# Feed-forward layer norm: gather the token-shifted row into one SBUF buffer, with full-width statistics and normalisation on one engine

A Trainium2 kernel in raw Bass, reviewed for correctness before it was run.

## The reference

~~~python
import numpy as np
import jax
import jax.numpy as jnp
def _softmax(x, axis=-1):
    return jax.nn.softmax(x, axis=axis)
def _gelu(x):
    return jax.nn.gelu(x, approximate=True)
def _silu(x):
    return jax.nn.silu(x)
def _sigmoid(x):
    return jax.nn.sigmoid(x)
def _layernorm(x, axis=-1, eps=1e-05):
    m = jnp.mean(x, axis=axis, keepdims=True)
    v = jnp.var(x, axis=axis, keepdims=True)
    return (x - m) / jnp.sqrt(v + eps)
def _scatter_add(tgt, idx, src, axis=0):
    return tgt.at[idx].add(src)
def _segment_sum(src, seg, n):
    return jax.ops.segment_sum(src, seg, n)
kernel_name = 'mk_adaln_d1_jaxref_r8_37ece9'
def setup_inputs(seed: int=0):
    np.random.seed(seed)
    _w = jnp.asarray
    def _L0_attn_setup():
        import jax, jax.numpy as jnp
        import numpy as np
        INFTY_APPROX = 1e+30
        ROTARY_BASE = 10000.0
        D_HEAD = 128
        def rope(x, base=ROTARY_BASE):
            *_, length, width = x.shape
            half = width // 2
            positions = jnp.arange(length)[:, None].astype(jnp.float32)
            ang_freqs = jnp.power(base, -jnp.arange(half) / half)[None, :]
            radians = positions * ang_freqs
            cos = jnp.cos(radians).astype(x.dtype)[None, None]
            sin = jnp.sin(radians).astype(x.dtype)[None, None]
            even, odd = jnp.split(x, 2, axis=-1)
            return jnp.concatenate([even * cos - odd * sin, even * sin + odd * cos], axis=-1)
        key = jax.random.key(seed)
        ks = jax.random.split(key, 5)
        B, T, M, H, D = (2, 256, 128, 8, D_HEAD)
        x = jax.random.normal(ks[0], (B, T, M), dtype=jnp.float32)
        scale = M ** (-0.5)
        wq = jax.random.normal(ks[1], (M, H, D), dtype=jnp.float32) * scale
        wk = jax.random.normal(ks[2], (M, H, D), dtype=jnp.float32) * scale
        wv = jax.random.normal(ks[3], (M, H, D), dtype=jnp.float32) * scale
        wo = jax.random.normal(ks[4], (H, D, M), dtype=jnp.float32) * scale
        return {'x': x, 'wq': wq, 'wk': wk, 'wv': wv, 'wo': wo}
    _L0_attn_in = _L0_attn_setup()
    def _L0_ffn_setup():
        import jax, jax.numpy as jnp
        import numpy as np
        DIM = 128
        DEPTH = 6
        HEADS = 16
        DIM_HEAD = 64
        WINDOW = 32
        INNER = HEADS * DIM_HEAD
        DIM_INNER = int(DIM * 4 * 2 / 3)
        QK_SCALE = 8.0
        def shift_tokens(t):
            a, s = jnp.split(t, 2, -1)
            s = jnp.pad(s, ((0, 0), (1, 0), (0, 0)))[:, :-1]
            return jnp.concatenate([a, s], -1)
        def l2norm(t):
            return t / jnp.maximum(jnp.linalg.norm(t, axis=-1, keepdims=True), 1e-12)
        def rotate_half(x):
            x1, x2 = jnp.split(x, 2, -1)
            return jnp.concatenate([-x2, x1], -1)
        def rotary_tables(n):
            half = jnp.arange(0, DIM_HEAD, 2, dtype=jnp.float32)
            inv_freq = 1.0 / 10000.0 ** (half / DIM_HEAD)
            t = jnp.arange(n, dtype=jnp.float32)
            freqs = t[:, None] * inv_freq[None, :]
            freqs = jnp.concatenate([freqs, freqs], -1)
            base_scale = (half + 0.4 * DIM_HEAD) / (1.4 * DIM_HEAD)
            power = (t - n // 2) / (WINDOW // 2)
            scale = base_scale[None, :] ** power[:, None]
            scale = jnp.concatenate([scale, scale], -1)
            return (freqs, scale)
        def local_attention(q, k, v):
            b, h, n, d = q.shape
            w = WINDOW
            nw = n // w
            bq = q.reshape(b, h, nw, w, d)
            bk = k.reshape(b, h, nw, w, d)
            bv = v.reshape(b, h, nw, w, d)
            def look(t):
                p = jnp.pad(t, ((0, 0), (0, 0), (1, 0), (0, 0), (0, 0)))
                return jnp.concatenate([p[:, :, :nw], p[:, :, 1:]], axis=3)
            bk2, bv2 = (look(bk), look(bv))
            seq = jnp.arange(n).reshape(nw, w)
            seq_p = jnp.pad(seq, ((1, 0), (0, 0)), constant_values=-1)
            jt = jnp.concatenate([seq_p[:nw], seq_p[1:]], axis=1)
            it = seq[:, :, None]
            jb = jt[:, None, :]
            mask = (it < jb) | (it > jb + w) | (jb == -1)
            sim = jnp.einsum('bhwie,bhwje->bhwij', bq, bk2) * QK_SCALE
            sim = jnp.where(mask, -jnp.finfo(sim.dtype).max, sim)
            attn = jax.nn.softmax(sim, -1)
            out = jnp.einsum('bhwij,bhwje->bhwie', attn, bv2)
            return out.reshape(b, h, n, d)
        def attn_layer(x, Wqkv, qs, ksc, Wo):
            b, n, _ = x.shape
            qkv = x @ Wqkv
            q, k, v = jnp.split(qkv, 3, -1)
            sh = lambda t: t.reshape(b, n, HEADS, DIM_HEAD).transpose(0, 2, 1, 3)
            q, k, v = (sh(q), sh(k), sh(v))
            q = l2norm(q) * qs
            k = l2norm(k) * ksc
            freqs, scale = rotary_tables(n)
            cos, sin = (jnp.cos(freqs), jnp.sin(freqs))
            q = q * cos * scale + rotate_half(q) * sin * scale
            inv = 1.0 / scale
            k = k * cos * inv + rotate_half(k) * sin * inv
            out = local_attention(q, k, v)
            out = out.transpose(0, 2, 1, 3).reshape(b, n, INNER)
            return out @ Wo
        def ffn_layer(x, g, bln, W1, b1, W2, b2):
            mu = x.mean(-1, keepdims=True)
            var = ((x - mu) ** 2).mean(-1, keepdims=True)
            xn = (x - mu) / jnp.sqrt(var + 1e-05) * g + bln
            hg = xn @ W1 + b1
            a, gate = jnp.split(hg, 2, -1)
            return a * jax.nn.gelu(gate, approximate=False) @ W2 + b2
        key = jax.random.key(seed)
        ks = jax.random.split(key, 8)
        B, N = (2, 256)
        init = lambda k, shape: jax.random.normal(k, shape, jnp.float32) * 0.02
        return {'x': jax.random.normal(ks[0], (B, N, DIM), jnp.float32), 'Wqkv': init(ks[1], (DEPTH, DIM, 3 * INNER)), 'q_scale': jnp.ones((DEPTH, DIM_HEAD), jnp.float32), 'k_scale': jnp.ones((DEPTH, DIM_HEAD), jnp.float32), 'Wo': init(ks[2], (DEPTH, INNER, DIM)), 'ln_g': jnp.ones((DEPTH, DIM), jnp.float32), 'ln_b': jnp.zeros((DEPTH, DIM), jnp.float32), 'W1': init(ks[3], (DEPTH, DIM, 2 * DIM_INNER)), 'b1': jnp.zeros((DEPTH, 2 * DIM_INNER), jnp.float32), 'W2': init(ks[4], (DEPTH, DIM_INNER, DIM)), 'b2': jnp.zeros((DEPTH, DIM), jnp.float32)}
    _L0_ffn_in = _L0_ffn_setup()
    _L0_c = _w((lambda *s: np.random.randn(*s).astype(np.float32) * 0.05)(8, 128))
    _L0_wmod = _w((lambda *s: np.random.randn(*s).astype(np.float32) * 0.05)(128, 6 * 128) * 128 ** (-0.5))
    _d = {'L0_attn_x': _L0_attn_in['x'], 'L0_attn_wq': _L0_attn_in['wq'], 'L0_attn_wk': _L0_attn_in['wk'], 'L0_attn_wv': _L0_attn_in['wv'], 'L0_attn_wo': _L0_attn_in['wo'], 'L0_ffn_Wqkv': _L0_ffn_in['Wqkv'], 'L0_ffn_q_scale': _L0_ffn_in['q_scale'], 'L0_ffn_k_scale': _L0_ffn_in['k_scale'], 'L0_ffn_Wo': _L0_ffn_in['Wo'], 'L0_ffn_ln_g': _L0_ffn_in['ln_g'], 'L0_ffn_ln_b': _L0_ffn_in['ln_b'], 'L0_ffn_W1': _L0_ffn_in['W1'], 'L0_ffn_b1': _L0_ffn_in['b1'], 'L0_ffn_W2': _L0_ffn_in['W2'], 'L0_ffn_b2': _L0_ffn_in['b2'], 'L0_c': _L0_c, 'L0_wmod': _L0_wmod}
    _x0 = _d['L0_attn_x']
    _d['L0_attn_x'] = jax.random.normal(jax.random.fold_in(jax.random.key(seed), 1), (8, 256, 128), dtype=_x0.dtype)
    del _x0
    return _d
def reference(L0_attn_x, L0_attn_wq, L0_attn_wk, L0_attn_wv, L0_attn_wo, L0_ffn_Wqkv, L0_ffn_q_scale, L0_ffn_k_scale, L0_ffn_Wo, L0_ffn_ln_g, L0_ffn_ln_b, L0_ffn_W1, L0_ffn_b1, L0_ffn_W2, L0_ffn_b2, L0_c, L0_wmod):
    def _L0_attn_ref(x, wq, wk, wv, wo):
        import jax, jax.numpy as jnp
        import numpy as np
        INFTY_APPROX = 1e+30
        ROTARY_BASE = 10000.0
        D_HEAD = 128
        def rope(x, base=ROTARY_BASE):
            *_, length, width = x.shape
            half = width // 2
            positions = jnp.arange(length)[:, None].astype(jnp.float32)
            ang_freqs = jnp.power(base, -jnp.arange(half) / half)[None, :]
            radians = positions * ang_freqs
            cos = jnp.cos(radians).astype(x.dtype)[None, None]
            sin = jnp.sin(radians).astype(x.dtype)[None, None]
            even, odd = jnp.split(x, 2, axis=-1)
            return jnp.concatenate([even * cos - odd * sin, even * sin + odd * cos], axis=-1)
        B, T, M = x.shape
        q = jnp.einsum('bim,mhd->bhid', x, wq)
        k = jnp.einsum('bim,mhd->bhid', x, wk)
        v = jnp.einsum('bim,mhd->bhid', x, wv)
        q = rope(q)
        k = rope(k)
        s = jnp.einsum('bhid,bhjd->bhij', q, k) / jnp.asarray(D_HEAD, q.dtype)
        i = jnp.arange(T)[:, None]
        j = jnp.arange(T)[None, :]
        mask = (i < j)[None, None]
        s = s - jnp.asarray(INFTY_APPROX, s.dtype) * mask
        p = jax.nn.softmax(s, axis=-1)
        o = jnp.einsum('bhij,bhjd->bhid', p, v)
        return jnp.einsum('bhid,hdm->bim', o, wo)
    def _L0_ffn_ref(x, Wqkv, q_scale, k_scale, Wo, ln_g, ln_b, W1, b1, W2, b2):
        import jax, jax.numpy as jnp
        import numpy as np
        DIM = 128
        DEPTH = 6
        HEADS = 16
        DIM_HEAD = 64
        WINDOW = 32
        INNER = HEADS * DIM_HEAD
        DIM_INNER = int(DIM * 4 * 2 / 3)
        QK_SCALE = 8.0
        def shift_tokens(t):
            a, s = jnp.split(t, 2, -1)
            s = jnp.pad(s, ((0, 0), (1, 0), (0, 0)))[:, :-1]
            return jnp.concatenate([a, s], -1)
        def l2norm(t):
            return t / jnp.maximum(jnp.linalg.norm(t, axis=-1, keepdims=True), 1e-12)
        def rotate_half(x):
            x1, x2 = jnp.split(x, 2, -1)
            return jnp.concatenate([-x2, x1], -1)
        def rotary_tables(n):
            half = jnp.arange(0, DIM_HEAD, 2, dtype=jnp.float32)
            inv_freq = 1.0 / 10000.0 ** (half / DIM_HEAD)
            t = jnp.arange(n, dtype=jnp.float32)
            freqs = t[:, None] * inv_freq[None, :]
            freqs = jnp.concatenate([freqs, freqs], -1)
            base_scale = (half + 0.4 * DIM_HEAD) / (1.4 * DIM_HEAD)
            power = (t - n // 2) / (WINDOW // 2)
            scale = base_scale[None, :] ** power[:, None]
            scale = jnp.concatenate([scale, scale], -1)
            return (freqs, scale)
        def local_attention(q, k, v):
            b, h, n, d = q.shape
            w = WINDOW
            nw = n // w
            bq = q.reshape(b, h, nw, w, d)
            bk = k.reshape(b, h, nw, w, d)
            bv = v.reshape(b, h, nw, w, d)
            def look(t):
                p = jnp.pad(t, ((0, 0), (0, 0), (1, 0), (0, 0), (0, 0)))
                return jnp.concatenate([p[:, :, :nw], p[:, :, 1:]], axis=3)
            bk2, bv2 = (look(bk), look(bv))
            seq = jnp.arange(n).reshape(nw, w)
            seq_p = jnp.pad(seq, ((1, 0), (0, 0)), constant_values=-1)
            jt = jnp.concatenate([seq_p[:nw], seq_p[1:]], axis=1)
            it = seq[:, :, None]
            jb = jt[:, None, :]
            mask = (it < jb) | (it > jb + w) | (jb == -1)
            sim = jnp.einsum('bhwie,bhwje->bhwij', bq, bk2) * QK_SCALE
            sim = jnp.where(mask, -jnp.finfo(sim.dtype).max, sim)
            attn = jax.nn.softmax(sim, -1)
            out = jnp.einsum('bhwij,bhwje->bhwie', attn, bv2)
            return out.reshape(b, h, n, d)
        def attn_layer(x, Wqkv, qs, ksc, Wo):
            b, n, _ = x.shape
            qkv = x @ Wqkv
            q, k, v = jnp.split(qkv, 3, -1)
            sh = lambda t: t.reshape(b, n, HEADS, DIM_HEAD).transpose(0, 2, 1, 3)
            q, k, v = (sh(q), sh(k), sh(v))
            q = l2norm(q) * qs
            k = l2norm(k) * ksc
            freqs, scale = rotary_tables(n)
            cos, sin = (jnp.cos(freqs), jnp.sin(freqs))
            q = q * cos * scale + rotate_half(q) * sin * scale
            inv = 1.0 / scale
            k = k * cos * inv + rotate_half(k) * sin * inv
            out = local_attention(q, k, v)
            out = out.transpose(0, 2, 1, 3).reshape(b, n, INNER)
            return out @ Wo
        def ffn_layer(x, g, bln, W1, b1, W2, b2):
            mu = x.mean(-1, keepdims=True)
            var = ((x - mu) ** 2).mean(-1, keepdims=True)
            xn = (x - mu) / jnp.sqrt(var + 1e-05) * g + bln
            hg = xn @ W1 + b1
            a, gate = jnp.split(hg, 2, -1)
            return a * jax.nn.gelu(gate, approximate=False) @ W2 + b2
        for i in range(DEPTH):
            x = attn_layer(shift_tokens(x), Wqkv[i], q_scale[i], k_scale[i], Wo[i]) + x
            x = ffn_layer(shift_tokens(x), ln_g[i], ln_b[i], W1[i], b1[i], W2[i], b2[i]) + x
        return x
    x = L0_attn_x
    mod = (_silu(L0_c) @ L0_wmod).reshape(L0_c.shape[0], 6, 1, -1)
    sa, ca, ga, sb, cb, gb = (mod[:, 0], mod[:, 1], mod[:, 2], mod[:, 3], mod[:, 4], mod[:, 5])
    ga = (2 * (ga >= 0) - 1) * jnp.maximum(jnp.abs(ga), 0.25)
    gb = (2 * (gb >= 0) - 1) * jnp.maximum(jnp.abs(gb), 0.25)
    h = _layernorm(x, axis=-1) * (1 + ca) + sa
    x = x + ga * _L0_attn_ref(h, L0_attn_wq, L0_attn_wk, L0_attn_wv, L0_attn_wo)
    h = _layernorm(x, axis=-1) * (1 + cb) + sb
    x = x + gb * _L0_ffn_ref(h, L0_ffn_Wqkv, L0_ffn_q_scale, L0_ffn_k_scale, L0_ffn_Wo, L0_ffn_ln_g, L0_ffn_ln_b, L0_ffn_W1, L0_ffn_b1, L0_ffn_W2, L0_ffn_b2)
    return x
_drawn_inputs = setup_inputs
def setup_inputs(seed=0):
    import zlib
    import numpy as np
    out = dict(_drawn_inputs(seed))
    spreads = {'L0_ffn_q_scale': (1.0, 0.6),
     'L0_ffn_k_scale': (1.0, 0.6),
     'L0_ffn_ln_g': (1.0, 0.6),
     'L0_ffn_ln_b': (0.0, 0.8),
     'L0_ffn_b1': (0.0, 0.8),
     'L0_ffn_b2': (0.0, 0.662)}
    factors = {'L0_attn_wq': 6.164, 'L0_attn_wk': 6.152, 'L0_ffn_W1': 7.452, 'L0_ffn_W2': 7.314}
    for name, (base, spread) in spreads.items():
        noise = np.random.default_rng([zlib.crc32(name.encode()), seed]).standard_normal(out[name].shape)
        drawn = base * np.exp(spread * noise) if base else spread * noise
        out[name] = jnp.asarray(drawn.astype(out[name].dtype))
    for name, factor in factors.items():
        out[name] = (out[name] * factor).astype(out[name].dtype)
    return out
~~~

## The kernel before

This version passed the check below.

Parts that the change does not touch are left out, as marked.

~~~python
from contextlib import ExitStack
import numpy as np
import concourse.bass as bass
from concourse import mybir
F32 = mybir.dt.float32
BF16 = mybir.dt.bfloat16
ACT = mybir.ActivationFunctionType
ALU = mybir.AluOpType
AX = mybir.AxisListType
P = 128
B, T, M = 8, 256, 128
NT = T // P
CH = 512
INNER = 1024
GROUPS = INNER // CH
DEPTH, HB, DB, WIN = 6, 16, 64, 32
NW = T // WIN
HA, DA = 8, 128
F = int(M * 4 * 2 / 3)
FCH = [min(P, F - n) for n in range(0, F, P)]
half = M // 2
FT = CH // P
FP = B * NT // FT
NEG = -1.0e30
QK = GROUPS * NT * 2
NCH = GROUPS * NT * 3
UNITS = 4
PAIRS = HB // 2
EPS = 1e-5
NEWTON = 3
RSQRT = 3 + 3 * NEWTON
I32 = mybir.dt.int32
FNORM = 4 + 3 * NEWTON
NORM = 4 + 3 * NEWTON
# ... lines 35 to 39 left out
def done(eng, ev, it, k=0):
# ... lines 41 to 43 left out
    eng.wait_ge(ev.sem, v)
def settle(eng, ev):
    eng.sem_inc(ev.sem, 1)
def free(eng, ev, it, k, ring):
    done(eng, ev, it, k - ring)
def build(nc, x, wq, wk, wv, wo, Wqkv, q_scale, k_scale, Wo, ln_g, ln_b, W1, b1, W2, b2, c, wmod,
          eye_in, masks_in, ropeA_in, ropeB_in, out):
    with ExitStack() as ctx:
        def sb(name, shape, dt=F32):
            return ctx.enter_context(nc.sbuf_tensor(name, shape, dt))
        def ev(name, per, credit=0, step=1):
            e = Ev(ctx.enter_context(nc.semaphore(name)), per, credit, step)
# ... lines 56 to 79 left out
        x1 = sb("x1", [P, B * NT, M])
        xr = sb("xr", [P, B * NT, M])
        gb = sb("gb", [P, B, M])
        wm = sb("wm", [P, 6 * M])
# ... lines 84 to 87 left out
        gate = sb("gate", [P, 2, M])
        ga = sb("ga", [P, 2, M])
        stat = sb("stat", [P, NT, 6])
        mv = sb("mv", [P, NT, 2])
        rstd = sb("rstd", [P, NT])
        var = sb("var", [P, NT])
        nt = sb("nt", [P, 2, 32])
        ln = sb("ln", [P, NT, M])
        hm = sb("hm", [P, NT, M])
        xcur = sb("xcur", [P, NT, M])
        hT = sb("hT", [P, T])
        xsT = sb("xsT", [P, T])
        raw = sb("raw", [P, 2, CH])
        sq = sb("sq", [P, 2, CH])
        ra = sb("ra", [P, 4, CH])
        rb = sb("rb", [P, 2, CH])
        qn = sb("qn", [P, 4, CH])
        ss = sb("ss", [P, 4, 8])
        sx = sb("sx", [P, 32])
        rs = sb("rs", [P, 4, 8])
        v = [sb(f"v{g}", [P, NT, CH]) for g in range(GROUPS)]
        vs = [sb(f"vs{g}", [P, NT, CH]) for g in range(GROUPS)]
        qT = [sb(f"qT{g}", [P, 4, T]) for g in range(GROUPS)]
        qd = [sb(f"qd{g}", [P, 4, NW, 2 * WIN]) for g in range(GROUPS)]
        kT = [sb(f"kT{g}", [P, 4, WIN + T]) for g in range(GROUPS)]
        dif = sb("dif", [P, 2, CH])
        pr = sb("pr", [P, 2, CH])
        mx = sb("mx", [P, 2, 8])
        sm = sb("sm", [P, 2, 8])
        rl = sb("rl", [P, 2, 8])
        pt = sb("pt", [P, 2, 4, 2, 2, 2 * WIN])
        ptA = sb("ptA", [P, 2, 3 * P])
        oT = sb("oT", [P, PAIRS, T])
        fst = sb("fst", [P, FT, 2, 6])
        fmv = sb("fmv", [P, FT, 2])
        frs = sb("frs", [P, FT])
        fnt = sb("fnt", [P, 3, FT])
        fln = qn[:, 0, :].rearrange("p (t m) -> p t m", t=FT)
        xnT = qn[:, 1, :]
        gel = rb
        fxa = raw[:, 0, 0:FT * half].rearrange("p (t m) -> p t m", t=FT)
        gT = ra
        yo = sb("yo", [P, NT, M])
        def bank(name):
            return ctx.enter_context(nc.psum_tensor(name, [P, CH], F32))
        pQ = [bank("pQ0"), bank("pQ1")]
        pT = bank("pT")
        pS = [bank("pS0"), bank("pS1")]
        pP = bank("pP")
        pO = bank("pO")
        pM = bank("pM")
        pV = [pO, pM]
        e_const = ev("e_const", 1, step=16 * 11)
        e_set = ev("e_set", 1)
        e_hold = ev("e_hold", 1)
        e_bar = ev("e_bar", 1)
        a_cT = ev("a_cT", 1)
        a_e = ev("a_e", 1)
        a_si = ev("a_si", 3)
        a_cb = ev("a_cb", 1)
        a_mo = ev("a_mo", 1)
        a_mc = ev("a_mc", 1)
        a_g = ev("a_g", 5)
        a_st = ev("a_st", 4)
        a_h = ev("a_h", 3)
        a_hT = ev("a_hT", 1)
        a_hc = ev("a_hc", 1)
        a_pj = ev("a_pj", NCH, NCH)
        a_ev = ev("a_ev", NCH, 2)
        a_ab = ev("a_ab", QK, 2)
        a_qn = ev("a_qn", QK, 2)
        a_tr = ev("a_tr", QK, 4)
        a_tc = ev("a_tc", QK, 1)
        a_S = ev("a_S", HA, HA)
# ... lines 162 to 173 left out
        a_str = ev("a_str", RSQRT)
        a_s2r = ev("a_s2r", RSQRT)
        a_x = ev("a_x", 2)
        e_wq = ev("e_wq", 1, step=16 * 8)
        e_w1 = ev("e_w1", 1, step=16 * 13)
        b_rp = ev("b_rp", 1)
        b_xc = ev("b_xc", 1)
        b_xt = ev("b_xt", 1, 1)
        b_xs = ev("b_xs", 1)
        b_pj = ev("b_pj", NCH, NCH)
        b_ev = ev("b_ev", NCH, 2)
        b_ss = ev("b_ss", QK)
        b_rs = ev("b_rs", GROUPS * NORM)
        b_ab = ev("b_ab", QK, 2)
        b_ad = ev("b_ad", QK, 2)
        b_qn = ev("b_qn", QK, 4)
        b_tr = ev("b_tr", QK, 4)
        b_tc = ev("b_tc", QK, 1)
        b_vs = [ev(f"b_vs{g}", 1, step=16 * 2) for g in range(GROUPS)]
        b_S = ev("b_S", UNITS, UNITS)
        b_mx = ev("b_mx", UNITS)
        b_sub = ev("b_sub", UNITS, 2)
        b_ex = ev("b_ex", UNITS, 2)
        b_sm = ev("b_sm", UNITS)
        b_rl = ev("b_rl", UNITS)
        b_pn = ev("b_pn", UNITS)
        b_pt = ev("b_pt", UNITS, 2)
        b_pc = ev("b_pc", UNITS, 1)
        b_pv = ev("b_pv", PAIRS, PAIRS)
        b_oc = ev("b_oc", PAIRS, 2)
        b_wo = ev("b_wo", 1, 1)
        b_wx = ev("b_wx", 1, 2)
        f_sh = ev("f_sh", 1)
        f_cp = ev("f_cp", 1)
        f_st = ev("f_st", 2)
        f_rs = ev("f_rs", FNORM, 0)
        f_la = ev("f_la", 1, 1)
        f_ls = ev("f_ls", 1, 1)
        f_xb = ev("f_xb", 1)
        f_lt = ev("f_lt", 1, 1)
        f_xn = ev("f_xn", 1, 1)
        f_h = ev("f_h", 3, 3)
        f_ge = ev("f_ge", 3)
        f_G = ev("f_G", 3, 3)
        f_y = ev("f_y", 3, 3)
        f_x = ev("f_x", 1, 1)
        o_m = ev("o_m", 3)
        o_out = ev("o_out", 1, step=16)
        block = ctx.enter_context(nc.Block())
        def barrier(eng, n):
            eng.drain().then_inc(e_bar.sem, 1)
            eng.wait_ge(e_bar.sem, (n + 1) * 4)
            settle(eng, e_hold)
        def rsqrt(e, evt, it, n, y, x_, h, t):
            k = [n * RSQRT]
            def then(i):
                i.then_inc(evt.sem, 1)
                done(e, evt, it, k[0])
                k[0] += 1
            then(e.tensor_scalar(t.bitcast(I32), x_.bitcast(I32), 1, None, ALU.arith_shift_right))
            then(e.tensor_scalar(y.bitcast(I32), t.bitcast(I32), -1.0, float(0x5F3759DF), ALU.mult, ALU.add))
            then(e.tensor_scalar(h, x_, -0.5, None, ALU.mult))
            for _ in range(NEWTON):
                then(e.tensor_tensor(t, y, y, ALU.mult))
                then(e.tensor_tensor(t, t, h, ALU.mult))
                then(e.scalar_tensor_tensor(y, t, 1.5, y, ALU.add, ALU.mult))
        def chunk(c):
            return c // 6, (c % 6) // 3, c % 3
        def a_front(en, e, b):
            if en == "dve":
                done(e, a_si, 0, 2)
                if not (isinstance(b, int) and b == 0):
                    done(e, a_mo, b - 1)
                e.tensor_copy(cb[:, :], cT[:, 3, bass.ds(b, 1)].to_broadcast([P, P])).then_inc(a_cb.sem, 1)
                xin = x0[:, bass.ds(b * NT, NT), :]
                settle(e, e_hold)
                for t in range(NT):
                    i = e.bn_stats(stat[:, t, :], xin[:, t, :])
                i.then_inc(a_st.sem, 1)
                done(e, a_st, b, 0)
                settle(e, e_hold)
                for t in range(NT):
                    i = e.bn_aggr(mv[:, t, :], stat[:, t, :])
                i.then_inc(a_st.sem, 1)
                done(e, a_st, b, 1)
# ... lines 259 to 261 left out
                for t in range(NT):
                    i = e.tensor_scalar(ln[:, t, :], xin[:, t, :], mv[:, t, 0:1], rstd[:, t:t + 1],
                                        ALU.subtract, ALU.mult)
                i.then_inc(a_st.sem, 1)
                done(e, a_mc, b)
# ... lines 267 to 281 left out
                done(e, a_g, b, 4)
                e.tensor_copy(gb[:, bass.ds(b, 1), :], gate[:, 1:2, :]).then_inc(a_h.sem, 1)
            if en == "pe":
                done(e, a_cb, b)
                free(e, a_ev, b, 1, 2)
                for n in range(2):
                    i = e.matmul(pQ[n][:, 0:3 * M], cb[:, :], wm[:, n * 3 * M:(n + 1) * 3 * M],
                                 start=True, stop=True)
                i.then_inc(a_mo.sem, 1)
                done(e, a_h, b, 1)
                for t in range(NT):
                    i = e.transpose(pM[:, t * M:(t + 1) * M], hm[:, t, :], ident)
                i.then_inc(a_hT.sem, 1)
            if en == "act":
# ... lines 296 to 298 left out
                for n in range(2):
                    i = e.copy(mod[:, 3 * n:3 * n + 3, :], pQ[n][:, 0:3 * M])
                i.then_inc(a_mc.sem, 1)
                done(e, a_hT, b)
                free(e, a_pj, b, 11, NCH)
                e.copy(hT[:, :], pM[:, 0:T]).then_inc(a_hc.sem, 1)
        def a_chunk(en, e, b, c_):
            g, t, kind = chunk(c_)
            j = g * 4 + t * 2 + kind
            if en == "pe":
# ... lines 309 to 312 left out
                e.matmul(pQ[c_ % 2][:, :], hT[:, t * P:(t + 1) * P], wqkvA[:, kind, g * CH:(g + 1) * CH],
                         start=True, stop=True).then_inc(a_pj.sem, 1)
            if en == "act":
                done(e, a_pj, b, c_)
                if kind == 2:
                    free(e, a_pv, b, 4 * g + 3, HA)
                    e.copy(v[g][:, t, :], pQ[c_ % 2][:, :]).then_inc(a_ev.sem, 1)
                else:
                    free(e, a_ab, b, j, 2)
                    e.copy(raw[:, j % 2, :], pQ[c_ % 2][:, :]).then_inc(a_ev.sem, 1)
            if en == "dve" and kind < 2:
                done(e, a_ev, b, c_)
                r = raw[:, j % 2, :].rearrange("p (h s d) -> p h s d", s=2, d=DA // 2)
                shape = [P, 4, 2, DA // 2]
                cos, sin = (ropeA[:, t:t + 1, n, :].rearrange("p o (s d) -> p o s d", s=2).to_broadcast(shape)
# ... lines 328 to 336 left out
        def a_turn(en, e, b, j):
# ... lines 338 to 344 left out
            if en == "act":
                done(e, a_tr, b, j)
                free(e, a_S, b, 4 * g + 3, HA)
                dst = kT[g][:, :, WIN + t * P:WIN + (t + 1) * P] if isk else qT[g][:, :, t * P:(t + 1) * P]
                e.copy(dst, pT[:, :].rearrange("p (h q) -> p h q", h=4)).then_inc(a_tc.sem, 1)
        def a_scores(en, e, b, h):
            g, s = h // 4, h % 2
            rows = ((0, P), (P, 3 * P))
            if en == "pe":
                done(e, a_tc, b, 4 * g + 3)
                free(e, a_ex, b, h, 2)
                e.matmul(pS[s][:, 0:3 * P], ident16[:, :], maskA[:, :], start=True, stop=False,
                         skip_group_check=True)
                for t, (lo, hi) in enumerate(rows):
                    i = e.matmul(pS[s][:, lo:hi], qT[g][:, h % 4, t * P:(t + 1) * P],
                                 kT[g][:, h % 4, WIN:WIN + (t + 1) * P], start=False, stop=True,
                                 skip_group_check=True)
                i.then_inc(a_S.sem, 1)
            if en == "dve":
                done(e, a_S, b, h)
                for t, (lo, hi) in enumerate(rows):
# ... lines 366 to 376 left out
        def a_norm(en, e, b, h):
            s = h % 2
            if en == "dve":
                done(e, a_ex, b, h)
                e.reciprocal(rl[:, s, 0:2], sm[:, s, 0:2]).then_inc(a_rl.sem, 1)
# ... lines 382 to 385 left out
        def a_values(en, e, b, h):
# ... lines 387 to 400 left out
            if en == "act":
                done(e, a_pt, b, h)
                free(e, a_pv, b, h, 2)
                e.copy(ptA[:, s, :], pP[:, 0:3 * P]).then_inc(a_pc.sem, 1)
                done(e, a_pv, b, h)
                if h == 0:
                    free(e, a_wo, b, 0, 1)
                e.copy(oT[:, h, :], pO[:, 0:T]).then_inc(a_oc.sem, 1)
        def a_out(en, e, b):
            if en == "pe":
                done(e, a_oc, b, HA - 1)
                done(e, a_hc, b)
                for t in range(NT):
                    for h in range(HA):
                        i = e.matmul(pM[:, t * M:(t + 1) * M], oT[:, h, t * P:(t + 1) * P], woA[:, h, :],
                                     start=(h == 0), stop=(h == HA - 1))
                i.then_inc(a_wo.sem, 1)
            if en == "dve":
                done(e, a_wo, b)
                xi, xo = x0[:, bass.ds(b * NT, NT), :], x1[:, bass.ds(b * NT, NT), :]
                e.tensor_tensor(yo[:, :, :], pM[:, 0:T].rearrange("p (t m) -> p t m", t=NT),
                                gate[:, 0:1, :].to_broadcast([P, NT, M]), ALU.mult).then_inc(a_y.sem, 1)
                done(e, a_y, b, 0)
# ... lines 424 to 472 left out
        def xt_copy(e, it, b):
            free(e, b_xt, it, 0, 1)
            settle(e, e_hold)
            e.tensor_copy(xcur[:, :, :], xr[:, bass.ds(b * NT, NT), :]).then_inc(b_xc.sem, 1)
        def xt_turn(e, it):
            done(e, b_xc, it)
# ... lines 479 to 482 left out
        def xt_shift(e, it):
            done(e, b_xt, it)
            free(e, b_pj, it, NCH - 1, NCH)
            e.copy(xsT[0:64, :], pM[0:64, 0:T])
            e.copy(xsT[64:P, 1:T], pM[64:P, 0:T - 1]).then_inc(b_xs.sem, 1)
        def proj(e, it, c_):
            g, t, kind = chunk(c_)
# ... lines 490 to 492 left out
            e.matmul(pQ[c_ % 2][:, :], xsT[:, t * P:(t + 1) * P], wqkvB[:, kind, g * CH:(g + 1) * CH],
                     start=True, stop=True).then_inc(b_pj.sem, 1)
        def evacuate(e, it, c_):
            g, t, kind = chunk(c_)
            j = g * 4 + t * 2 + kind
            done(e, b_pj, it, c_)
            if kind == 2:
                free(e, b_pv, it, 4 * g + 3, PAIRS)
                e.copy(v[g][:, t, :], pQ[c_ % 2][:, :]).then_inc(b_ev.sem, 1)
            else:
                free(e, b_ab, it, j, 2)
# ... lines 504 to 567 left out
        def turn_copy(e, it, j):
# ... lines 569 to 575 left out
            else:
                for s in range(2):
                    i = e.copy(qd[g][64 * s:64 * s + 64, :, 4 * t:4 * t + 4, WIN * s:WIN * s + WIN],
                               pT[64 * s:64 * s + 64, :].rearrange("p (h w q) -> p h w q", h=4, w=4))
                i.then_inc(b_tc.sem, 1)
        def scores(e, it, u):
            g, s = u // 2, u % 2
            done(e, b_tc, it, 4 * g + 3)
            free(e, b_sub, it, u, 2)
            e.matmul(pS[s][:, :], ident16[:, :], maskB[:, :], start=True, stop=False, skip_group_check=True)
            for p2 in range(2):
                for w in range(NW):
                    lo = p2 * 256 + (w // 2) * 64
                    i = e.matmul(pS[s][64 * (w % 2):64 * (w % 2) + 64, lo:lo + 64],
                                 qd[g][:, 2 * (u % 2) + p2, w, :],
                                 kT[g][:, 2 * (u % 2) + p2, WIN * w:WIN * w + 2 * WIN],
                                 start=False, stop=True, skip_group_check=True)
            i.then_inc(b_S.sem, 1)
        def less_max(e, it, u):
# ... lines 595 to 600 left out
            e.tensor_tensor(dif[:, s, :].rearrange("p (n k) -> p n k", k=64), sc,
                            mx[:, s, :].unsqueeze(2).to_broadcast([P, 8, 64]), ALU.subtract)\
             .then_inc(b_sub.sem, 1)
        def exponent(e, it, u):
# ... lines 605 to 627 left out
        def copy_p(e, it, u):
# ... lines 629 to 632 left out
            for h in range(2):
                i = e.copy(dst[64 * h:64 * h + 64, :, h, :], src[64 * h:64 * h + 64, :, :])
            i.then_inc(b_pc.sem, 1)
        def values(e, it, k, first=False, nxt=True):
            u, g, p2, pair = k // 2, k // 4, k % 2, k % 4
            if p2 == 0:
# ... lines 639 to 648 left out
            for t in range(NT):
                for par in range(2):
                    i = e.matmul(o[:, t, :, par, :], (v if par else vs)[g][:, t, pair * P:(pair + 1) * P],
                                 pt[:, u % 2, 2 * p2 + t, par, :, :], start=(t == 0 and par == 0), stop=True,
                                 skip_group_check=True)
            i.then_inc(b_pv.sem, 1)
        def copy_o(e, it, k):
# ... lines 656 to 659 left out
            for h in range(2):
                i = e.copy(oT[64 * h:64 * h + 64, k, :].rearrange("p (w q) -> p w q", q=WIN),
                           o[64 * h:64 * h + 64, :, h, :])
            i.then_inc(b_oc.sem, 1)
# ... lines 664 to 670 left out
        def out_add(e, it, b):
            done(e, b_wo, it)
            xd = xr[:, bass.ds(b * NT, NT), :]
            e.tensor_tensor(xd, pO[:, 0:T].rearrange("p (t m) -> p t m", t=NT), xd, ALU.add)\
             .then_inc(b_wx.sem, 1)
        def move_values(e, it, g):
            done(e, b_ev, it, g * 6 + 5)
            settle(e, e_hold)
            free(e, b_pv, it, 4 * g + 3, PAIRS)
            settle(e, e_hold)
            e.dma_start(vs[g][WIN:P, :, :], v[g][0:P - WIN, :, :]).then_inc(b_vs[g].sem, 16)
            e.dma_start(vs[g][0:WIN, 1, :], v[g][P - WIN:P, 0, :]).then_inc(b_vs[g].sem, 16)
        def slot(en, e, it, b, g, F_, K_, L_, first=False, nxt=False):
            ib, gb_ = (it, g - 1) if g else (it - 1, GROUPS - 1)
            il, gl = it - 1, g
            c0, j0 = 6 * g, 4 * g
# ... lines 687 to 689 left out
            F = lambda f, *a: steps.append((F_, f, a))
            K = lambda f, *a: steps.append((K_, f, a))
            L = lambda f, *a: steps.append((L_, f, a))
# ... lines 693 to 715 left out
            if en == "act":
# ... lines 717 to 735 left out
                K(copy_o, ib, k0 + 1)
            if en == "dve":
                F(rotate, it, j0)
                F(rotate, it, j0 + 1)
# ... lines 740 to 756 left out
                for j in range(4):
                    F(normalise, it, j0 + j)
            if en == "pool":
                F(rotate_add, it, j0)
                F(rotate_add, it, j0 + 1)
                F(rotate_add, it, j0 + 2)
                K(soft_norm, ib, u0)
                F(rotate_add, it, j0 + 3)
                K(soft_norm, ib, u0 + 1)
                if nxt:
                    F(xt_copy, it + 1, b + 1)
            for on, f, a in steps:
                if on:
                    f(e, *a)
        def b_pass(en, e, l, b, first=False, last=False):
            it = l * B + b
            slot(en, e, it, b, 0, True, not first, not first)
            slot(en, e, it, b, 1, True, True, not first, first, not last)
        def b_attention(en, e, l):
            if en == "pool":
                xt_copy(e, l * B, 0)
            if en == "pe":
                xt_turn(e, l * B)
            if en == "act":
                xt_shift(e, l * B)
            b_pass(en, e, l, 0, first=True)
            with e.Fori(1, B - 1) as b:
                b_pass(en, e, l, b)
            b_pass(en, e, l, B - 1, last=True)
            slot(en, e, (l + 1) * B, B, 0, False, True, True)
            slot(en, e, (l + 1) * B, B, 1, False, False, True)
        tiles = lambda f: bass.ds(f * FT, FT)
        def l_shift(e, it, f):
            free(e, f_ls, it, 0, 1)
            e.matmul(pM[:, 0:FT * half], down, xr[:, tiles(f), half:M], start=True, stop=False,
                     skip_group_check=True)
            o = pM[:, 0:FT * half].rearrange("p (b t m) -> p b t m", t=NT, m=half)
            e.matmul(o[:, :, 1, :], wrap, xr[:, tiles(f), half:M].rearrange("p (b t) m -> p b t m", t=NT)[:, :, 0, :],
                     start=False, stop=True, skip_group_check=True).then_inc(f_sh.sem, 1)
        def l_copy(e, it, f):
            free(e, f_la, it, 0, 1)
            settle(e, e_hold)
            e.tensor_copy(fxa, xr[:, tiles(f), 0:half]).then_inc(f_cp.sem, 1)
        def l_stats(e, it, f):
            for t in range(FT):
                e.bn_stats(fst[:, t, 0, :], xr[:, bass.ds(f * FT + t, 1), 0:half].rearrange("p o m -> p (o m)"))
            done(e, f_sh, it)
            settle(e, e_hold)
            for t in range(FT):
                i = e.bn_stats(fst[:, t, 1, :], pM[:, t * half:(t + 1) * half])
            i.then_inc(f_st.sem, 1)
            done(e, f_st, it, 0)
            settle(e, e_hold)
            for t in range(FT):
                i = e.bn_aggr(fmv[:, t, :], fst[:, t, :, :])
            i.then_inc(f_st.sem, 1)
        def l_chain(e, it):
            t, h, x_ = (fnt[:, n, :] for n in range(3))
            y = frs[:, :]
            k = [0]
            def then(i):
                i.then_inc(f_rs.sem, 1)
                k[0] += 1
            def before():
                done(e, f_rs, it, k[0] - 1)
            done(e, f_st, it, 1)
            then(e.tensor_scalar(x_, fmv[:, :, 1], EPS, None, ALU.add))
            yield
            before()
            then(e.tensor_scalar(t.bitcast(I32), x_.bitcast(I32), 1, None, ALU.arith_shift_right))
            yield
            before()
            free(e, f_la, it, 0, 1)
            then(e.tensor_scalar(y.bitcast(I32), t.bitcast(I32), -1.0, float(0x5F3759DF), ALU.mult, ALU.add))
            then(e.tensor_scalar(h, x_, -0.5, None, ALU.mult))
            yield
            for _ in range(NEWTON):
                before()
                then(e.tensor_tensor(t, y, y, ALU.mult))
                yield
                before()
                then(e.tensor_tensor(t, t, h, ALU.mult))
                yield
                before()
                then(e.scalar_tensor_tensor(y, t, 1.5, y, ALU.add, ALU.mult))
                yield
        def l_norm(e, it, f, dve):
            done(e, f_rs, it, FNORM - 1)
            settle(e, e_hold)
            done(e, f_cp, it)
            settle(e, e_hold)
            free(e, f_lt, it, 0, 1)
            settle(e, e_hold)
            for t in range(FT):
                if dve:
                    i = e.tensor_scalar(fln[:, t, half:M], pM[:, t * half:(t + 1) * half],
                                        fmv[:, t, 0:1], frs[:, t:t + 1], ALU.subtract, ALU.mult)
                else:
                    i = e.tensor_scalar(fln[:, t, 0:half], fxa[:, t, :],
                                        fmv[:, t, 0:1], frs[:, t:t + 1], ALU.subtract, ALU.mult)
            i.then_inc((f_ls if dve else f_la).sem, 1)
        def l_bias(e, it, f):
            done(e, f_la, it)
            settle(e, e_hold)
            xd = xr[:, tiles(f), :]
            e.tensor_tensor(xd, xd, b2b[:, :, :].to_broadcast([P, FT, M]), ALU.add).then_inc(f_xb.sem, 1)
        def l_turn(e, it):
            done(e, f_la, it)
            done(e, f_ls, it)
            free(e, f_xn, it, 0, 1)
            for t in range(FT):
                i = e.transpose(pT[:, t * P:(t + 1) * P], fln[:, t, :], ident)
            i.then_inc(f_lt.sem, 1)
        def l_scale(e, it):
            done(e, f_lt, it)
            free(e, f_h, it, 2, 3)
            e.tensor_scalar(xnT, pT[:, :], lng[:, 0:1], lnb[:, 0:1], ALU.mult, ALU.add)\
             .then_inc(f_xn.sem, 1)
        def m_hidden(e, it, n):
            k = FCH[n]
            if n == 0:
                done(e, f_xn, it)
            done(e, f_G, it, (-1, -2, 0)[n])
            for h, bk in ((1, pS), (0, pQ)):
                i = e.matmul(bk[n % 2][0:k, :], w1[:, h * F + n * P:h * F + n * P + k], xnT,
                             start=True, stop=True)
            i.then_inc(f_h.sem, 1)
        def m_gelu(e, it, n):
            k = FCH[n]
            done(e, f_h, it, n)
            done(e, f_G, it, n - 2 if n else -1)
            e.activation(gel[0:k, n % 2, :], pS[n % 2][0:k, :], ACT.Gelu, bias=b1c[0:k, 1, n:n + 1])\
             .then_inc(f_ge.sem, 1)
        def m_gate(e, it, n):
            k = FCH[n]
            done(e, f_ge, it, n)
            free(e, f_y, it, n, 3)
            e.scalar_tensor_tensor(gT[0:k, n, :], pQ[n % 2][0:k, :], b1c[0:k, 0, n:n + 1], gel[0:k, n % 2, :],
                                   ALU.add, ALU.mult).then_inc(f_G.sem, 1)
        def m_out(e, it, n):
            k = FCH[n]
            done(e, f_G, it, n)
            if n == 0:
                free(e, f_x, it, 0, 1)
            for t in range(FT):
                i = e.matmul(pO[:, t * P:(t + 1) * P], gT[0:k, n, t * P:(t + 1) * P], w2[0:k, n, :],
                             start=(n == 0 and t == 0), stop=(n == 2), skip_group_check=True)
            i.then_inc(f_y.sem, 1)
        def m_add(e, it, f):
            done(e, f_xb, it)
            done(e, f_y, it, 2)
            xd = xr[:, tiles(f), :]
            e.tensor_tensor(xd, pO[:, :].rearrange("p (t m) -> p t m", t=FT), xd, ALU.add).then_inc(f_x.sem, 1)
        def f_slot(en, e, it, f, M_, L_):
            steps = []
            m = lambda fn, *a: steps.append((M_, fn, a))
            n_ = lambda fn, *a: steps.append((L_, fn, a))
            nx = it + 1
            if en == "pe":
                n_(l_shift, nx, f + 1)
                m(m_hidden, it, 0)
                m(m_hidden, it, 1)
                m(m_out, it, 0)
                m(m_hidden, it, 2)
                m(m_out, it, 1)
                n_(l_turn, nx)
                m(m_out, it, 2)
            if en == "act":
                for n in range(3):
                    m(m_gelu, it, n)
            if en == "dve":
                chain = l_chain(e, nx)
                link = lambda *a: next(chain, None)
                n_(l_stats, nx, f + 1)
                n_(link)
                m(m_gate, it, 0)
                for _ in range(5):
                    n_(link)
                m(m_gate, it, 1)
                for _ in range(7):
                    n_(link)
                n_(l_norm, nx, f + 1, True)
                m(m_gate, it, 2)
                n_(l_scale, nx)
                m(m_add, it, f)
            if en == "pool":
                n_(l_copy, nx, f + 1)
                n_(l_norm, nx, f + 1, False)
                n_(l_bias, nx, f + 1)
            for on, fn, a in steps:
                if on:
                    fn(e, *a)
        def b_feed_forward(en, e, l):
            f_slot(en, e, l * FP - 1, -1, False, True)
            with e.Fori(0, FP - 1) as f:
                f_slot(en, e, l * FP + f, f, True, True)
            f_slot(en, e, l * FP + (FP - 1), FP - 1, True, False)
        def run(en, e):
            done(e, e_set, 0)
            if en == "pe":
                e.transpose(pM[:, 0:B], cr[:, :], eye[0:B, 0, 0:B]).then_inc(a_cT.sem, 1)
            if en == "act":
                done(e, a_cT, 0)
                e.activation(cT[:, 1, :], pM[:, 0:B], ACT.Exp, scale=-1.0)
                e.copy(cT[:, 0, :], pM[:, 0:B]).then_inc(a_e.sem, 1)
            if en == "dve":
                done(e, a_e, 0)
                e.tensor_scalar(cT[:, 1, :], cT[:, 1, :], 1.0, None, ALU.add).then_inc(a_si.sem, 1)
                done(e, a_si, 0, 0)
                e.reciprocal(cT[:, 2, :], cT[:, 1, :]).then_inc(a_si.sem, 1)
                done(e, a_si, 0, 1)
                e.tensor_tensor(cT[:, 3, :], cT[:, 0, :], cT[:, 2, :], ALU.mult).then_inc(a_si.sem, 1)
            barrier(e, 0)
            with e.Fori(0, B) as b:
                a_pass(en, e, b)
            barrier(e, 1)
            with e.Fori(0, DEPTH) as l:
                done(e, e_wq, l)
                if en == "dve":
                    e.tensor_tensor(rope[:, :, :, :], ropeB[:, :, :, :],
                                    qks[:, :, :].unsqueeze(1).to_broadcast([P, NT, 4, DB]), ALU.mult)\
                     .then_inc(b_rp.sem, 1)
                    done(e, b_rp, l)
                    settle(e, e_hold)
                b_attention(en, e, l)
                barrier(e, l * 2 + 2)
                done(e, e_w1, l)
                settle(e, e_hold)
                b_feed_forward(en, e, l)
                barrier(e, l * 2 + 3)
            if en == "dve":
                for b0 in range(0, 2):
                    lo, hi = b0 * B // 2, (b0 + 1) * B // 2
                    y = xr[:, lo * NT:hi * NT, :].rearrange("p (b t) m -> p b t m", t=NT)
                    e.tensor_tensor(y, y, gb[:, lo:hi, :].unsqueeze(2).to_broadcast([P, B // 2, NT, M]),
                                    ALU.mult).then_inc(o_m.sem, 1)
                done(e, o_m, 0, 1)
                e.tensor_tensor(x1[:, :, :], x1[:, :, :], xr[:, :, :], ALU.add).then_inc(o_m.sem, 1)
        def load_layer_attention(e, l):
            row = lambda a, n: a[bass.ds(l, 1), n].to_broadcast([P, n.stop - n.start])
            lo, hi, full = slice(0, DB // 2), slice(DB // 2, DB), slice(0, DB)
            e.dma_start(wqkvB[:, :, :], Wqkv[bass.ds(l, 1), :, :].rearrange("o m (n c) -> (o m) n c", n=3))\
             .then_inc(e_wq.sem, 16)
            e.dma_start(woB[:, :, :], Wo[bass.ds(l, 1), :, :].rearrange("o (k p) m -> p (o k) m", p=P))\
             .then_inc(e_wq.sem, 16)
            for n, a in enumerate((q_scale, k_scale)):
# ... lines 1003 to 1005 left out
        def load_layer_feed_forward(e, l):
            e.dma_start(w1[:, :], W1[bass.ds(l, 1), :, :].rearrange("o m f -> (o m) f")).then_inc(e_w1.sem, 16)
            for n in range(3):
                k = min(P, F - n * P)
                e.dma_start(w2[0:k, n, :], W2[bass.ds(l, 1), n * P:n * P + k, :].rearrange("o f m -> (o f) m"))\
                 .then_inc(e_w1.sem, 16)
            for n, k in enumerate(FCH):
                for h in range(2):
                    lo = h * F + n * P
                    e.dma_start(b1c[0:k, h, n:n + 1], b1[bass.ds(l, 1), lo:lo + k].rearrange("o f -> f o"))\
                     .then_inc(e_w1.sem, 16)
            e.dma_start(b2b[:, 0, :], b2[bass.ds(l, 1), :].to_broadcast([P, M])).then_inc(e_w1.sem, 16)
            e.dma_start(lng[:, :], ln_g[bass.ds(l, 1), :].rearrange("o m -> m o")).then_inc(e_w1.sem, 16)
            e.dma_start(lnb[:, :], ln_b[bass.ds(l, 1), :].rearrange("o m -> m o")).then_inc(e_w1.sem, 16)
        @block.sync
        def _(e):
# ... lines 1022 to 1031 left out
            with e.Fori(0, DEPTH) as l:
                e.wait_ge(e_bar.sem, l * 8 + 4)
                settle(e, e_hold)
                load_layer_attention(e, l)
                e.wait_ge(e_bar.sem, l * 8 + 8)
                settle(e, e_hold)
                load_layer_feed_forward(e, l)
                with e.Fori(0, B) as b:
# ... lines 1040 to 1048 left out
        def _(e):
# ... lines 1050 to 1058 left out
            e.tensor_copy(maskB[:, :], mask_f[:, 1, :]).then_inc(e_set.sem, 1)
            run("dve", e)
        @block.scalar
        def _(e):
# ... lines 1063 to 1066 left out
def tables():
    f = np.float32
    pos = np.arange(T, dtype=f)
    freq = np.power(f(10000.0), (-np.arange(half) / f(half)).astype(f)).astype(f)
    rad = (pos[:, None] * freq[None, :]).astype(f)
    c, s = np.cos(rad).astype(f), np.sin(rad).astype(f)
# ... lines 1073 to 1095 left out
_INS = ["L0_attn_x", "L0_attn_wq", "L0_attn_wk", "L0_attn_wv", "L0_attn_wo", "L0_ffn_Wqkv", "L0_ffn_q_scale",
        "L0_ffn_k_scale", "L0_ffn_Wo", "L0_ffn_ln_g", "L0_ffn_ln_b", "L0_ffn_W1", "L0_ffn_b1", "L0_ffn_W2",
        "L0_ffn_b2", "L0_c", "L0_wmod"]
def kernel(**inputs):
    import concourse.bacc as bacc
    from concourse.bass_utils import run_bass_kernel_spmd
    nc = bacc.Bacc("TRN2", target_bir_lowering=False, num_devices=1)
    arrays = {name: np.ascontiguousarray(inputs[name]) for name in _INS}
    for name, table in zip(("eye", "masks", "rope_a", "rope_b"), tables()):
        arrays[name] = table
    args = []
    for name, a in arrays.items():
        args.append(nc.dram_tensor(f"in_{name}", a.shape, mybir.dt.from_np(a.dtype), kind="ExternalInput").ap())
    args.append(nc.dram_tensor("out_0", (B, T, M), F32, kind="ExternalOutput").ap())
# ... lines 1110 to 1113 left out
~~~

## The change

The feed-forward's layer norm worked on two half-rows, one taken from `xr` and one from the shifted product in `pM`, with statistics merged by `bn_aggr` and normalisation split between the Vector and Pool engines. Here Pool copies the unshifted half and the Scalar engine evacuates the shifted half into one buffer, `fx`. The Vector engine then needs one `bn_stats` and one `tensor_scalar` per 128-wide row. `pM` is released as soon as it has been copied out, and the `b2` residual bias can be added as soon as both readers of `xr` are done.

~~~diff
--- before.py
+++ after.py
@@ -117,16 +117,16 @@
         rl = sb("rl", [P, 2, 8])
         pt = sb("pt", [P, 2, 4, 2, 2, 2 * WIN])
         ptA = sb("ptA", [P, 2, 3 * P])
         oT = sb("oT", [P, PAIRS, T])
-        fst = sb("fst", [P, FT, 2, 6])
+        fst = sb("fst", [P, FT, 6])
         fmv = sb("fmv", [P, FT, 2])
         frs = sb("frs", [P, FT])
         fnt = sb("fnt", [P, 3, FT])
         fln = qn[:, 0, :].rearrange("p (t m) -> p t m", t=FT)
         xnT = qn[:, 1, :]
         gel = rb
-        fxa = raw[:, 0, 0:FT * half].rearrange("p (t m) -> p t m", t=FT)
+        fx = raw[:, 0, :].rearrange("p (t m) -> p t m", t=FT)
         gT = ra
         yo = sb("yo", [P, NT, M])
         def bank(name):
             return ctx.enter_context(nc.psum_tensor(name, [P, CH], F32))
@@ -203,13 +203,13 @@
         b_oc = ev("b_oc", PAIRS, 2)
         b_wo = ev("b_wo", 1, 1)
         b_wx = ev("b_wx", 1, 2)
         f_sh = ev("f_sh", 1)
-        f_cp = ev("f_cp", 1)
+        f_xa = ev("f_xa", 1)
+        f_xs = ev("f_xs", 1, 1)
         f_st = ev("f_st", 2)
         f_rs = ev("f_rs", FNORM, 0)
-        f_la = ev("f_la", 1, 1)
-        f_ls = ev("f_ls", 1, 1)
+        f_ln = ev("f_ln", 1, 1)
         f_xb = ev("f_xb", 1)
         f_lt = ev("f_lt", 1, 1)
         f_xn = ev("f_xn", 1, 1)
         f_h = ev("f_h", 3, 3)
@@ -786,30 +786,34 @@
             slot(en, e, (l + 1) * B, B, 0, False, True, True)
             slot(en, e, (l + 1) * B, B, 1, False, False, True)
         tiles = lambda f: bass.ds(f * FT, FT)
         def l_shift(e, it, f):
-            free(e, f_ls, it, 0, 1)
+            free(e, f_xs, it, 0, 1)
             e.matmul(pM[:, 0:FT * half], down, xr[:, tiles(f), half:M], start=True, stop=False,
                      skip_group_check=True)
             o = pM[:, 0:FT * half].rearrange("p (b t m) -> p b t m", t=NT, m=half)
             e.matmul(o[:, :, 1, :], wrap, xr[:, tiles(f), half:M].rearrange("p (b t) m -> p b t m", t=NT)[:, :, 0, :],
                      start=False, stop=True, skip_group_check=True).then_inc(f_sh.sem, 1)
-        def l_copy(e, it, f):
-            free(e, f_la, it, 0, 1)
+        def l_first(e, it, f):
+            free(e, f_ln, it, 0, 1)
             settle(e, e_hold)
-            e.tensor_copy(fxa, xr[:, tiles(f), 0:half]).then_inc(f_cp.sem, 1)
+            e.tensor_copy(fx[:, :, 0:half], xr[:, tiles(f), 0:half]).then_inc(f_xa.sem, 1)
+        def l_second(e, it):
+            done(e, f_sh, it)
+            free(e, f_ln, it, 0, 1)
+            e.copy(fx[:, :, half:M], pM[:, 0:FT * half].rearrange("p (t m) -> p t m", m=half)).then_inc(f_xs.sem, 1)
         def l_stats(e, it, f):
-            for t in range(FT):
-                e.bn_stats(fst[:, t, 0, :], xr[:, bass.ds(f * FT + t, 1), 0:half].rearrange("p o m -> p (o m)"))
-            done(e, f_sh, it)
+            done(e, f_xa, it)
+            settle(e, e_hold)
+            done(e, f_xs, it)
             settle(e, e_hold)
             for t in range(FT):
-                i = e.bn_stats(fst[:, t, 1, :], pM[:, t * half:(t + 1) * half])
+                i = e.bn_stats(fst[:, t, :], fx[:, t, :])
             i.then_inc(f_st.sem, 1)
             done(e, f_st, it, 0)
             settle(e, e_hold)
             for t in range(FT):
-                i = e.bn_aggr(fmv[:, t, :], fst[:, t, :, :])
+                i = e.bn_aggr(fmv[:, t, :], fst[:, t, :])
             i.then_inc(f_st.sem, 1)
         def l_chain(e, it):
             t, h, x_ = (fnt[:, n, :] for n in range(3))
             y = frs[:, :]
@@ -825,9 +829,8 @@
             before()
             then(e.tensor_scalar(t.bitcast(I32), x_.bitcast(I32), 1, None, ALU.arith_shift_right))
             yield
             before()
-            free(e, f_la, it, 0, 1)
             then(e.tensor_scalar(y.bitcast(I32), t.bitcast(I32), -1.0, float(0x5F3759DF), ALU.mult, ALU.add))
             then(e.tensor_scalar(h, x_, -0.5, None, ALU.mult))
             yield
             for _ in range(NEWTON):
@@ -839,31 +842,24 @@
                 yield
                 before()
                 then(e.scalar_tensor_tensor(y, t, 1.5, y, ALU.add, ALU.mult))
                 yield
-        def l_norm(e, it, f, dve):
+        def l_norm(e, it):
             done(e, f_rs, it, FNORM - 1)
+            free(e, f_lt, it, 0, 1)
+            for t in range(FT):
+                i = e.tensor_scalar(fln[:, t, :], fx[:, t, :], fmv[:, t, 0:1], frs[:, t:t + 1],
+                                    ALU.subtract, ALU.mult)
+            i.then_inc(f_ln.sem, 1)
+        def l_bias(e, it, f):
+            done(e, f_sh, it)
             settle(e, e_hold)
-            done(e, f_cp, it)
-            settle(e, e_hold)
-            free(e, f_lt, it, 0, 1)
-            settle(e, e_hold)
-            for t in range(FT):
-                if dve:
-                    i = e.tensor_scalar(fln[:, t, half:M], pM[:, t * half:(t + 1) * half],
-                                        fmv[:, t, 0:1], frs[:, t:t + 1], ALU.subtract, ALU.mult)
-                else:
-                    i = e.tensor_scalar(fln[:, t, 0:half], fxa[:, t, :],
-                                        fmv[:, t, 0:1], frs[:, t:t + 1], ALU.subtract, ALU.mult)
-            i.then_inc((f_ls if dve else f_la).sem, 1)
-        def l_bias(e, it, f):
-            done(e, f_la, it)
+            done(e, f_xa, it)
             settle(e, e_hold)
             xd = xr[:, tiles(f), :]
             e.tensor_tensor(xd, xd, b2b[:, :, :].to_broadcast([P, FT, M]), ALU.add).then_inc(f_xb.sem, 1)
         def l_turn(e, it):
-            done(e, f_la, it)
-            done(e, f_ls, it)
+            done(e, f_ln, it)
             free(e, f_xn, it, 0, 1)
             for t in range(FT):
                 i = e.transpose(pT[:, t * P:(t + 1) * P], fln[:, t, :], ident)
             i.then_inc(f_lt.sem, 1)
@@ -921,8 +917,9 @@
                 m(m_out, it, 1)
                 n_(l_turn, nx)
                 m(m_out, it, 2)
             if en == "act":
+                n_(l_second, nx)
                 for n in range(3):
                     m(m_gelu, it, n)
             if en == "dve":
                 chain = l_chain(e, nx)
@@ -934,15 +931,14 @@
                     n_(link)
                 m(m_gate, it, 1)
                 for _ in range(7):
                     n_(link)
-                n_(l_norm, nx, f + 1, True)
+                n_(l_norm, nx)
                 m(m_gate, it, 2)
                 n_(l_scale, nx)
                 m(m_add, it, f)
             if en == "pool":
-                n_(l_copy, nx, f + 1)
-                n_(l_norm, nx, f + 1, False)
+                n_(l_first, nx, f + 1)
                 n_(l_bias, nx, f + 1)
             for on, fn, a in steps:
                 if on:
                     fn(e, *a)
~~~

## The check

The check is the build for the chip, then a run in the instruction-level simulator with its race detector on. The run must end, and the outputs must be finite and agree with the reference within bounds. The ways it can end:

A. it passes
B. a data race: two accesses to the same memory (SBUF, PSUM or DRAM) that nothing orders, a PSUM bank conflict among them
C. a semaphore race: a wait that different increments can meet, or an increment or clear that is not ordered with a wait and can change what the wait sees
D. deadlock or hang: instructions wait on each other for ever, whether the build finds the cycle, the simulator stops, or the run times out
E. NaN or inf turns up in an output or on the way
F. wrong values: finite, but they differ from the reference by more than the check allows
G. a read of memory that was never written or still holds another tile's data, or an access out of bounds
H. the build refuses the kernel: no space, an operand or instruction that the hardware rules do not allow, or a check of the builder such as low-precision accumulation
I. the chip stops the program with an error

## The review, before the run

**fx (riskiest: two writers, one reader, aliases `raw[:, 0, :]`).** The size is FT*M = 4*128 = 512 = CH, so it fills slot 0 of `raw` exactly.
- Pool writes columns 0:64 of each row and ACT writes 64:128. The bytes are disjoint and together cover the buffer, so nothing unwritten is read.
- Both writers run `free(e, f_ln, it, 0, 1)`, so they wait for the previous `l_norm`, the last reader of `fx`.
- The reader, `l_stats`, waits `done(e, f_xa, it)` and `done(e, f_xs, it)`. `l_norm` follows on the same engine.
- Attention's use of `raw` is separated by `barrier`, which drains all four compute engines.

**pM.** PE writes it in `l_shift` and ACT is now the only reader in this phase.
- `l_second` waits `done(e, f_sh, it)`. The next write waits `free(e, f_xs, it, 0, 1)`.
- DVE no longer touches the bank. ACT otherwise reads `pS`, DVE reads `pQ`, `pT` and `pO`, so no bank is shared unordered.
- The start/accumulate pair of matmuls is unchanged.

**xr.** `l_bias` now runs earlier, so every reader of the old values needs checking.
- PE's shift reads are covered by `done(e, f_sh, it)`. Pool's copy is covered by `done(e, f_xa, it)`.
- `l_stats` no longer reads `xr`.
- `m_add` works on tiles `f` behind `f_xb`, while the L side works on tiles `f + 1`. These are disjoint.

**fmv, frs, fst.** The `free(e, f_la, ...)` in `l_chain` is gone.
- It protected `frs` from Pool's normalise, which no longer exists; the only reader is now DVE itself.
- The overwrite is still ordered: previous `l_norm` → `f_ln` → Pool's `l_first` → `f_xa` → DVE `l_stats`.
- The waits on `f_st` and `f_rs` between dependent DVE instructions remain.

**fln.** `l_norm` keeps `free(e, f_lt, it, 0, 1)`. `l_turn` waits the single `f_ln`, which the last of the four in-order instructions increments after all 128 columns are written.

**Counts.**
- Each of `f_xa`, `f_xs` and `f_ln` gets one increment per L step, from one engine. That is 4 per layer: the prologue plus three trips, with FP = 8*2/4 = 4.
- The prologue has nx = l*4. With credit 1, `free` asks for l*4 + 1 and the semaphore holds 1 + 4l. `f_xa` has no credit and is used only through `done`.
- `l_chain` makes 1 + 1 + 2 + 9 = 13 increments = FNORM, in 12 yields against 13 links.

**Deadlock.**
- ACT's new first step waits on PE's first step of the slot and on the previous slot's `f_ln`.
- PE's `l_shift` waits on the previous slot's `f_xs`.
- Of the other engines, DVE's `l_stats` waits only on Pool's and ACT's first steps.
- `m_gate(it, 0)` needs `m_gelu(it, 0)`, which sits behind `l_second` but depends on nothing later on DVE.
- `l_turn(nx)` needs `l_norm(nx)`, which comes after `m_gate(it, 1)`; PE has already issued `m_hidden(it, 1)`. There is no cycle.

**Build.**
- `bn_stats` over 128 columns into 6 values, and `bn_aggr` from `[P, 6]`, match the existing `stat[:, t, :]` use in `a_front`.
- `l_norm` drops its `settle` calls. Two waits before a two-pointer `tensor_scalar` already occur in `l_scale`, and two before an ACT instruction in `m_gelu`.
- Pool touches SBUF only. All operands are fp32 and start at partition 0. The semaphore count is unchanged and `fst` shrinks.

**Numerics.** The mean and variance cover the same 128 values. The Trainium skill's ScalarE page lists copy as a filler in every table set, so the evacuation between Gelu calls should not force a wrong table.

**Least trust:** the earlier `l_bias`, with `fx` being refilled by two engines. Each access there has a quoted wait.

A 93%, B 2%, C 1%, D 1%, E 0.5%, F 1%, G 0.5%, H 1%, I 0%.

Forecast: A.

## The result

The version passed the check.

## An earlier try

An earlier version of this change failed with a data race:

~~~text
RaceCondition: Single-core race (core 0)
WRITE(xr) without proper synchronization with prior op READ(xr) which is Pool instruction #181, but this WRITE is only synchronized with Pool instructions through #180.
Prior Instruction I-538 :  PL TensorCopy out=[dt.float32@raw_set:[[1024, 128], [128, 4], [1, 64]]] in=[dt.float32@xr_set:[[2048, 128], [128, 4], [1, 64]]]  update:S[f_xa]++1
Current Instruction I-541 :  PL TensorTensor out=[dt.float32@xr_set:[[2048, 128], [1, 512]]] in=[dt.float32@xr_set:[[2048, 128], [1, 512]], dt.float32@b2b_set:[[128, 128], [0, 4], [1, 128]]] op=AluOpType.add  update:S[f_xb]++1
~~~

From that version to this one:

~~~diff
--- before.py
+++ after.py
@@ -847,18 +847,20 @@
             done(e, f_rs, it, FNORM - 1)
             free(e, f_lt, it, 0, 1)
             for t in range(FT):
                 i = e.tensor_scalar(fln[:, t, :], fx[:, t, :], fmv[:, t, 0:1], frs[:, t:t + 1],
                                     ALU.subtract, ALU.mult)
             i.then_inc(f_ln.sem, 1)
         def l_bias(e, it, f):
             done(e, f_sh, it)
             settle(e, e_hold)
+            done(e, f_xa, it)
+            settle(e, e_hold)
             xd = xr[:, tiles(f), :]
             e.tensor_tensor(xd, xd, b2b[:, :, :].to_broadcast([P, FT, M]), ALU.add).then_inc(f_xb.sem, 1)
         def l_turn(e, it):
             done(e, f_ln, it)
             free(e, f_xn, it, 0, 1)
             for t in range(FT):
                 i = e.transpose(pT[:, t * P:(t + 1) * P], fln[:, t, :], ident)
             i.then_inc(f_lt.sem, 1)
         def l_scale(e, it):
~~~

## Why

The change makes `l_bias` overwrite `xr` in place much sooner, and the check turned on the order of that write.

**`xr`: the write that was moved forward.** Before the change, `l_bias` waited `done(e, f_la, it)`. Pool's own normalise came behind `f_cp`, which Pool's copy raised, and behind `f_rs`, which came behind `f_st`, which DVE raised after its own reads and after `f_sh`. One late wait therefore covered every reader of `xr`. After the change the readers are PE in `l_shift` and Pool in `l_first`, and `l_bias` gives each its own wait.
- PE is covered by `done(e, f_sh, it)`. The event is raised by the second matmul, and the skill's TensorE page says matmuls complete in program order, so the first is done too.
- Pool's copy is covered by `done(e, f_xa, it)`.

The earlier try decides the second point. It lacked only the `f_xa` wait and its `settle`. The detector named `TensorCopy` reading `xr` and `TensorTensor` writing it, both on Pool. The write was ordered only "through #180", while the read was #181. `f_sh` is raised by PE, which had not waited for anything behind this copy, so waiting on it says nothing about Pool's own copy. Issue order on Pool was not accepted as completion. With the wait added, the version passed.

**`fx`: two writers and one reader.** Pool fills columns 0:64 of each row and ACT fills 64:128. `l_stats` waits on both `f_xa` and `f_xs`, and `l_norm` follows later on the same engine. Both writers run `free(e, f_ln, it, 0, 1)`, so neither refills the buffer before the previous normalise has read it. Without that line in `l_first`, Pool's refill would be unordered with `l_norm` (not run). ACT's refill also stands behind `f_sh`, which PE raises after the `f_ln` wait of the previous `l_turn`.

**`pM`.** PE writes it behind `free(e, f_xs, it, 0, 1)`, and ACT reads it behind `done(e, f_sh, it)`. In the feed-forward, DVE has left this bank. Leaving the old `f_ls` event and its release in place would have waited on an event that nothing raises any more (not run).

**`fmv` and `frs`.** The removed `free(e, f_la, it, 0, 1)` in `l_chain` held back DVE's overwrite of `frs` until Pool's reads of it were done, and those reads are gone. DVE's own reuse is still ordered through semaphores: `l_norm` raises `f_ln`, Pool and ACT wait on it, they raise `f_xa` and `f_xs`, and the next `l_stats` waits on those. Some such order matters, because the earlier try shows a same-engine write after a read being refused on Pool.

**Counts.** FP is 8*2/4 = 4. The prologue and three trips give four increments per layer on each of `f_xa`, `f_xs` and `f_ln`, each from one engine. `f_xs` and `f_ln` carry a credit of 1 because they are used through `free`; `f_xa` is used only through `done` and carries none. `Ev` and part of the body of `done` are left out, so the exact thresholds are read from the pattern of the other events.

**Values.** Each row's statistics cover the same 128 numbers as before, in one group instead of two merged ones, and the outputs agreed.

The runs do not show which other waits are strictly needed, since no version without them was run. They say nothing about speed.

## On a chip

A simulator pass leaves open how the two Pool instructions of the earlier try would have behaved on silicon. The skill's GPSIMD page documents stale data between consecutive Pool instructions for partitions that a different core wrote, whereas here the copy reads, and the add then overwrites, the same partitions. Timing and the numerical behaviour of `bn_stats` on a chip are also open, and no run shown covers them.

## The review in hindsight

The forecast was right. The step that decided it was listing the readers of `xr` once `l_bias` had moved forward and matching each to a wait: "PE's shift reads are covered by `done(e, f_sh, it)`. Pool's copy is covered by `done(e, f_xa, it)`." The second half is exactly what separates the passing version from the earlier try. It also put its least trust in the earlier `l_bias`, which is where the earlier try failed.

There are two small weaknesses. The review did not say that the `f_xa` wait is Pool waiting on Pool, and so is easy to take for a redundant line. It also stated the thresholds of `free` as plain numbers, although `Ev` and part of the body of `done` are left out; those numbers were inferred from the constructor arguments.

The chain it gave for `fmv` and `frs`, through `f_ln`, `l_first` and `f_xa` back to DVE, was the right check, since same-engine order alone had already been refused on Pool.

## What to carry to other kernels

When an in-place update is moved earlier, list every reader of the old values again and give each one a wait that covers its completion; a late wait may have covered several readers at once. Include readers on the updating engine itself: the earlier try was refused for a Pool copy followed by a Pool write of the same bytes, with only another engine's semaphore waited on between them. A wait on an engine's own event is therefore not redundant merely because the instructions are issued in order.
